# A change to a kernel

A Trainium2 kernel in raw Bass. Each change is traced through the code before it is run; then its result is given, and at the end why.

## The inputs

From the reference program:

~~~python
kernel_name = 'mk_flamingo_gated_d2_seqx_r4_a4b20e'
~~~

The reference program's inputs, by name, type and shape:

~~~text
x: float32 [16, 256, 256]
ctx_1024: float32 [16, 256, 256]
itok_BxSx2_0_63: int32 [16, 256, 2]
mask_Bx1xSxS2_ik1: int32 [16, 1, 256, 256]
g_xattn: float32 [2]
g_ffn: float32 [2]
L0_xattn_Wq: float32 [256, 256]
L0_xattn_bq: float32 [256]
L0_xattn_Wk: float32 [256, 256]
L0_xattn_bk: float32 [256]
L0_xattn_Wv: float32 [256, 256]
L0_xattn_bv: float32 [256]
L0_xattn_Wp: float32 [256, 256]
L0_xattn_bp: float32 [256]
L0_ffn_gate_w: float32 [8, 256]
L0_ffn_gate_bias: float32 [8]
L0_ffn_w1: float32 [8, 512, 256]
L0_ffn_w2: float32 [8, 256, 512]
L0_ffn_w3: float32 [8, 512, 256]
L0_ffn_sw1: float32 [512, 256]
L0_ffn_sw2: float32 [256, 512]
L0_ffn_sw3: float32 [512, 256]
L1_xattn_W_q: float32 [256, 1024]
L1_xattn_b_q: float32 [1024]
L1_xattn_W_k: float32 [256, 1024]
L1_xattn_b_k: float32 [1024]
L1_xattn_W_v: float32 [256, 1024]
L1_xattn_b_v: float32 [1024]
L1_xattn_W_o: float32 [1024, 256]
L1_xattn_b_o: float32 [256]
L1_ffn_clip_x: float32 [1]
L1_ffn_clip_down: float32 [1]
L1_ffn_w_gate: float32 [704, 256]
L1_ffn_w_up: float32 [704, 256]
L1_ffn_w_down: float32 [256, 704]
~~~

## The kernel

This version passes the check below. Parts that the changes do not touch are left out, as marked.

~~~python
import concourse.bass as bass
from concourse import mybir
from contextlib import ExitStack
import math
import numpy as np
F32 = mybir.dt.float32
F16 = mybir.dt.float16
BF16 = mybir.dt.bfloat16
I32 = mybir.dt.int32
U32 = mybir.dt.uint32
ACT = mybir.ActivationFunctionType
ALU = mybir.AluOpType
AX = mybir.AxisListType
B, S, D = 16, 256, 256
P = 128
TILES = B * S // P
KD = D // P
H = 16
# ... lines 19 to 21 left out
    def __init__(self, sem, per, start=1):
        self.sem, self.per, self.start = sem, per, start
    def wait(self, eng, b, k):
        eng.wait_ge(self.sem, b * self.per + k + self.start)
class Chain:
    def __init__(self, sem, per):
        self.sem, self.per = sem, per
# ... lines 29 to 36 left out
class Scope:
    taken = []
    def __init__(self, nc, ctx, tag):
        self.nc, self.ctx, self.tag = nc, ctx, tag
    def sb(self, name, shape, dt=F32):
        return self.ctx.enter_context(self.nc.sbuf_tensor(f"{self.tag}_{name}", shape, dt))
    def ps(self, name, shape, dt=F32):
        return self.ctx.enter_context(self.nc.psum_tensor(f"{self.tag}_{name}", shape, dt))
    def sem(self, name):
        sem = self.nc.alloc_semaphore(f"{self.tag}_{name}")
        Scope.taken.append(sem)
        return sem
    def counter(self, name, per, start=1):
        sig = Counter(self.sem(name), per, start)
        if start:
            self.nc.sync.sem_inc(sig.sem, start)
        return sig
    def chain(self, name, per):
        return Chain(self.sem(name), per)
def end_of_part(nc):
    nc.clear_and_free_semaphores(list(Scope.taken))
    Scope.taken.clear()
    nc.all_engine_barrier()
def three_products(nc, out, a_hi, a_lo, b_hi, b_lo, chunks):
    n = 0
    last = None
    for kt in range(chunks):
        for a, b in ((a_hi, b_hi), (a_hi, b_lo), (a_lo, b_hi)):
            last = nc.tensor.matmul(out, a(kt), b(kt), start=(n == 0), stop=(n == 3 * chunks - 1))
            n += 1
    return last
def setup_phase(nc, ctx, X, x_d, itok_d, g_x_d, g_f_d, consts):
# ... lines 69 to 86 left out
    with nc.Block() as block:
# ... lines 88 to 113 left out
        def _(dve):
# ... lines 115 to 123 left out
            link(nc.vector.tensor_scalar(turns[:], turns[:], ROUND, None, ALU.subtract))
# ... lines 125 to 142 left out
                link(nc.vector.tensor_copy(cv[:, :, :, i, :], cs[:]))
                link(nc.vector.tensor_scalar(sv[:, :, :, i, :], sn[:], 2.0 * i - 1.0, None, ALU.mult))
        @block.scalar
        def _(act):
            act.wait_ge(g_in, 32)
            nc.scalar.activation(gates[:], graw[:], ACT.Tanh)
# ... lines 149 to 157 stand in the diff
    r = s.sb("r", [P, TILES])
    stats_done, steps, var_ready, root_ready = s.sem("stats_done"), s.sem("steps"), s.sem("var_ready"), s.sem("root_ready")
# ... lines 160 to 169 stand in the diff
                ch.link(dve, ins)
            link(nc.vector.tensor_tensor(dm[:], st[:, :, 1], st[:, :, 4], ALU.subtract))
            link(nc.vector.tensor_tensor(mean[:], st[:, :, 1], st[:, :, 4], ALU.add))
            link(nc.vector.tensor_scalar(mean[:], mean[:], 0.5, None, ALU.mult))
            link(nc.vector.tensor_tensor(dm[:], dm[:], dm[:], ALU.mult))
            link(nc.vector.tensor_tensor(v[:], st[:, :, 2], st[:, :, 5], ALU.add))
            link(nc.vector.tensor_scalar(v[:], v[:], 1.0 / D, EPS, ALU.mult, ALU.add))
            link(nc.vector.scalar_tensor_tensor(v[:], dm[:], 0.25, v[:], ALU.mult, ALU.add))
            dve.sem_inc(var_ready, 1)
            dve.wait_ge(root_ready, 1)
            link(nc.vector.reciprocal(r[:], t[:]))
            link(nc.vector.tensor_tensor(dm[:], r[:], r[:], ALU.mult))
            link(nc.vector.tensor_tensor(dm[:], dm[:], v[:], ALU.mult))
            link(nc.vector.tensor_scalar(dm[:], dm[:], -0.5, 1.5, ALU.mult, ALU.add))
            link(nc.vector.tensor_tensor(rstd[:], r[:], dm[:], ALU.mult))
        @block.scalar
        def _(act):
            act.wait_ge(var_ready, 1)
# ... lines 188 to 214 stand in the diff
    def turn(n):
        for plan in plans:
            for do in plan.get(n, []):
                do()
    return [lambda n=n: turn(n) for n in range(turns)]
def pipeline(eng, front, back):
# ... lines 221 to 225 left out
                steps_back[k]()
    run(front(0, 0), [])
    with eng.Fori(0, B // 2 - 1) as i:
        b = i * 2
        run(front(b + 1, 1), back(b, 0))
# ... lines 231 to 237 stand in the diff
    W = {n: (s.sb(f"w{n}h", [P, KD * D], F16), s.sb(f"w{n}l", [P, KD * D], F16)) for n in "qkvp"}
    bias = s.sb("bias", [P, 4, D])
    with ExitStack() as c2:
        load_split(nc, c2, "w0", [(w_d[n].rearrange("(k p) n -> p k n", p=P), W[n][0][:], W[n][1][:]) for n in "qkvp"], KD * D)
    Wv = {n: tuple(t[:].rearrange("p (k n) -> p k n", k=KD) for t in W[n]) for n in "qkvp"}
    GW = 64
# ... lines 244 to 247 left out
    xn = s.sb("xn", [P, 2, D])
# ... lines 249 to 252 left out
    Qst, Kst = s.sb("Qst", [P, 2, H, GW]), s.sb("Kst", [P, 2, H, GW])
    Qst16 = s.sb("Qst16", [P, 2, H, GW], F16)
# ... lines 255 to 273 left out
    xn_ready, x_hi, x_lo = s.counter("xn_ready", 1), s.counter("x_hi", 1), s.counter("x_lo", 1)
# ... lines 275 to 283 left out
    o_ready, o_hi, o_lo, x_done = s.counter("o_ready", 2), s.counter("o_hi", 1), s.counter("o_lo", 1), s.counter("x_done", 1)
# ... lines 285 to 288 left out
    def front_order(steps, scores, last, ahead=[]):
# ... lines 290 to 294 left out
    with nc.Block() as block:
        @block.sync
        def _(sp):
            for i, n in enumerate("qkvp"):
                sp.dma_start(bias[:, i, :], bias_d[n].partition_broadcast(P)).then_inc(consts_in, 16)
            src = ctxT_d.rearrange("(k p) t -> p k t", p=P)
            with sp.Fori(0, B) as b:
                ctx_lo.wait(sp, b, 0)
                sp.dma_start(ctxin[:], src[:, :, bass.ts(b, S)]).then_inc(ctx_in.sem, 16)
        @block.gpsimd
        def _(pool):
# ... lines 306 to 312 left out
            with pool.Fori(0, B) as b:
                ctx_hi.wait(pool, b, 1)
                nc.gpsimd.tensor_tensor(cl[:], ctxin[:], ch[:], ALU.subtract).then_inc(ctx_lo.sem, 1)
        CLEARED = 14
        @block.tensor
        def _(pe):
# ... lines 319 to 325 left out
            def front(b, par):
# ... lines 327 to 332 left out
                def inputs():
                    xn_ready.wait(pe, b, 1)
# ... lines 335 to 376 left out
            def back(b, par):
# ... lines 378 to 398 left out
                def by_token():
                    pv_out.wait(pe, b, 4)
                    for j in range(2):
                        (x_done, o_ready)[j].wait(pe, b, j)
# ... lines 403 to 422 left out
        def _(act):
            act.wait_ge(cleared, CLEARED)
            def context_high(b, first):
# ... lines 426 to 428 left out
                nc.scalar.activation(ch[:], ctxin[:], ACT.Copy).then_inc(ctx_hi.sem, 1)
            def ahead(b):
                return [lambda: context_high(b + 1, False)] if not isinstance(b, int) or b < B - 1 else []
            def front(b, par):
                def inputs():
                    f_full.wait(act, b, 1)
                    nc.scalar.activation(xh[:].rearrange("p k t -> p (k t)"), pF[0][:], ACT.Copy).then_inc(x_hi.sem, 1)
# ... lines 436 to 442 left out
                def q32_copies():
                    for q in range(4):
                        f_full.wait(act, b, 11 + q)
                        nc.scalar.activation(Q32[par][:, 2 * q:2 * q + 2, :].rearrange("p a t -> p (a t)"), pF[q % 2][:],
                                             ACT.Copy).then_inc(q32_ready.sem, 1)
                return front_order([inputs, none, k_copies], None, q32_copies, ahead(b))
            def back(b, par):
# ... lines 450 to 454 left out
                def finish():
                    g_full.wait(act, b, 3)
                    nc.scalar.activation(oh[:].rearrange("p k t -> p (k t)"), pG[:], ACT.Copy).then_inc(o_hi.sem, 1)
# ... lines 458 to 461 left out
        def _(dve):
# ... lines 463 to 466 left out
            def normalised(b, first):
# ... lines 468 to 473 left out
                last.then_inc(xn_ready.sem, 1)
            def ahead(b):
                return [lambda: normalised(b + 1, False)] if not isinstance(b, int) or b < B - 1 else []
            def front(b, par):
# ... lines 478 to 493 left out
                def inputs():
                    front_steps.begin(b)
                    x_hi.wait(dve, b, 1)
                    nc.vector.tensor_tensor(xl[:].rearrange("p k t -> p (k t)"), pF[0][:], xh[:].rearrange("p k t -> p (k t)"),
                                            ALU.subtract).then_inc(x_lo.sem, 1)
# ... lines 499 to 529 left out
                def q16_copies():
                    for q in range(2):
                        f_full.wait(dve, b, 9 + q)
                        src = pF[q % 2][:].bitcast(F16)
                        for h in range(2):
                            last = nc.vector.tensor_copy(Q16[h][64 * h:64 * h + 64, 4 * q:4 * q + 4, :].rearrange("p a t -> p (a t)"),
                                                         src[64 * h:64 * h + 64, :])
# ... lines 537 to 547 left out
            def back(b, par):
# ... lines 549 to 553 left out
                def normalise():
                    back_steps.begin(b)
                    for j in range(2):
                        g_full.wait(dve, b, j + 1)
                        sums = pG[:].rearrange("p (h r) -> p h r", r=32)
                        back_steps.link(dve, nc.vector.reciprocal(rec[:, j, :], sums[:, :, dh]))
                        nc.vector.tensor_tensor(heads(O[:, j, :]), sums[:, :, 0:dh], rec[:, j:j + 1, :].rearrange("p a h -> p h a").broadcast_to([P, H, dh]),
                                                ALU.mult).then_inc(o_ready.sem, 1)
                def low():
                    o_hi.wait(dve, b, 1)
                    nc.vector.tensor_tensor(ol[:].rearrange("p k t -> p (k t)"), pG[:], oh[:].rearrange("p k t -> p (k t)"),
                                            ALU.subtract).then_inc(o_lo.sem, 1)
                def residual():
                    g_full.wait(dve, b, 4)
                    back_steps.link(dve, nc.vector.tensor_tensor(proj[:], pG[:].rearrange("p (t d) -> p t d", t=2),
                                                                 bias[:, 3:4, :].broadcast_to([P, 2, D]), ALU.add))
# ... lines 570 to 581 stand in the diff
    INNER = H * dh
    PAIRS = H // 2
    MASKED = -2.0 ** 40
    W = {n: (s.sb(f"w{n}h", [P, KD * INNER], F16), s.sb(f"w{n}l", [P, KD * INNER], F16)) for n in "qkvo"}
    with ExitStack() as c2:
        load_split(nc, c2, "w1", [(w_d[n].rearrange("(k p) n -> p k n", p=P), W[n][0][:], W[n][1][:]) for n in "qkvo"], KD * INNER)
# ... lines 588 to 593 left out
    xn = s.sb("xn", [P, 2, D])
# ... lines 595 to 622 left out
    xn_ready, x_hi, x_lo = s.counter("xn_ready", 1), s.counter("x_hi", 1), s.counter("x_lo", 1)
# ... lines 624 to 632 left out
    g_full, x_done = s.counter("g_full", 1), s.counter("x_done", 1)
# ... lines 634 to 636 left out
    def front_order(first, keys, values, queries, scores, last, more={}):
        def jobs(turns, job):
# ... lines 639 to 641 left out
    with nc.Block() as block:
        @block.sync
        def _(sp):
            sp.dma_start(bqk[:, 0, :], bias_d["q"]).then_inc(consts_in, 16)
            sp.dma_start(bqk[:, 1, :], bias_d["k"]).then_inc(consts_in, 16)
            sp.dma_start(bv[:], bias_d["v"].partition_broadcast(P)).then_inc(consts_in, 16)
            sp.dma_start(bo[:], bias_d["o"].partition_broadcast(P)).then_inc(consts_in, 16)
            src = ctxT_d.rearrange("(k p) t -> p k t", p=P)
            mq = mask_d.rearrange("(t p) k -> p t k", p=P)
            mk = maskT_d.rearrange("(t p) q -> p t q", p=P)
            with sp.Fori(0, B) as b:
                ctx_lo.wait(sp, b, 0)
                sp.dma_start(ctxin[:], src[:, :, bass.ts(b, S)]).then_inc(ctx_in.sem, 16)
                masks.wait(sp, b, 0)
                sp.dma_start(maskin[:, 0, :, :], mq[:, bass.ds(2 * b, 2), :]).then_inc(mask_in.sem, 16)
                sp.dma_start(maskin[:, 1, :, :], mk[:, bass.ds(2 * b, 2), :]).then_inc(mask_in.sem, 16)
        @block.gpsimd
        def _(pool):
# ... lines 660 to 668 left out
            def context_low(b):
                ctx_hi.wait(pool, b, 1)
                nc.gpsimd.tensor_tensor(cl[:], ctxin[:], ch[:], ALU.subtract).then_inc(ctx_lo.sem, 1)
# ... lines 672 to 675 left out
            def back(b, par):
                def low(p2):
                    o_hi.wait(pool, b, p2 + 1)
                    nc.gpsimd.tensor_tensor(ol[:, p2, :], ON[:, p2 % 2, :], oh[:, p2, :], ALU.subtract).then_inc(o_lo.sem, 1)
# ... lines 680 to 684 left out
        def _(pe):
            pe.wait_ge(cleared, CLEARED)
            def front(b, par):
# ... lines 688 to 694 left out
                def inputs():
                    xn_ready.wait(pe, b, 1)
# ... lines 697 to 736 left out
            def back(b, par):
                def negated():
                    neg_parts.wait(pe, b, 1)
                    x_done.wait(pe, b, 0)
# ... lines 741 to 757 left out
                def project(p2):
                    o_lo.wait(pe, b, p2 + 1)
                    for j in range(2):
                        ts = slice(j * P, (j + 1) * P)
# ... lines 762 to 787 left out
        def _(act):
            act.wait_ge(cleared, CLEARED)
            act.wait_ge(consts_in, 64)
            def context_high(b, first):
# ... lines 792 to 794 left out
                nc.scalar.activation(ch[:], ctxin[:], ACT.Copy).then_inc(ctx_hi.sem, 1)
            def ahead(b):
                return [lambda: context_high(b + 1, False)] if not isinstance(b, int) or b < B - 1 else []
            def front(b, par):
                def inputs():
                    f_full.wait(act, b, 1)
                    nc.scalar.activation(xh[:].rearrange("p k t -> p (k t)"), pF[0][:], ACT.Copy).then_inc(x_hi.sem, 1)
# ... lines 802 to 818 left out
            def back(b, par):
# ... lines 820 to 824 left out
                def evacuate(p2):
                    pv_full.wait(act, b, p2 + 1)
                    on_ready.wait(act, b, max(p2 - 1, 0))
                    nc.scalar.activation(OS[p2 % 2][:], pO[:], ACT.Copy).then_inc(pv_out.sem, 1)
                def high(p2):
                    on_ready.wait(act, b, p2 + 1)
                    if p2 == 0:
                        g_full.wait(act, b, 0)
                    nc.scalar.activation(oh[:, p2, :], ON[:, p2 % 2, :], ACT.Copy).then_inc(o_hi.sem, 1)
# ... lines 834 to 839 left out
        def _(dve):
            dve.wait_ge(cleared, CLEARED)
            dve.wait_ge(consts_in, 64)
            def normalised(b, first):
# ... lines 844 to 849 left out
                last.then_inc(xn_ready.sem, 1)
            def ahead(b):
                return [lambda: normalised(b + 1, False)] if not isinstance(b, int) or b < B - 1 else []
            def front(b, par):
                def inputs():
                    x_hi.wait(dve, b, 1)
                    nc.vector.tensor_tensor(xl[:].rearrange("p k t -> p (k t)"), pF[0][:], xh[:].rearrange("p k t -> p (k t)"),
                                            ALU.subtract).then_inc(x_lo.sem, 1)
# ... lines 858 to 861 left out
                def keys(q):
                    k_hi.wait(dve, b, q + 1)
                    for a in range(2):
                        p2 = 2 * q + a
                        for h in range(2):
                            r = slice(64 * h, 64 * h + 64)
                            last = nc.vector.scalar_tensor_tensor(KL[par][h][r, p2, :], pF[(1 + q) % 2][r, a * S:(a + 1) * S],
                                                                  bqk[r, 1, p2:p2 + 1], KH[par][h][r, p2, :], ALU.add, ALU.subtract)
# ... lines 870 to 875 left out
                def queries(q):
                    q_hi.wait(dve, b, q + 1)
                    for a in range(2):
                        p2 = 2 * q + a
                        last = nc.vector.scalar_tensor_tensor(QL[par][:, p2, :], pF[(9 + q) % 2][:, a * S:(a + 1) * S],
                                                              bqk[:, 0, p2:p2 + 1], QH[par][:, p2, :], ALU.add, ALU.subtract)
# ... lines 882 to 888 left out
                def negate():
# ... lines 890 to 893 left out
                    neg_steps.link(dve, nc.vector.tensor_tensor(nR[:], nM[:], NM[:, :, 0, :], ALU.subtract))
                    neg_steps.link(dve, nc.vector.tensor_copy(NM[:, :, 1, :], nR[:]))
                    nc.vector.tensor_tensor(NM[:, :, 2, :], nR[:], NM[:, :, 1, :], ALU.subtract).then_inc(neg_parts.sem, 1)
                    neg_steps.end()
                return front_order([inputs], keys, values, queries, maxima, [negate], {8: [make_masks, *ahead(b)]})
            def back(b, par):
# ... lines 900 to 911 left out
                    nc.vector.tensor_tensor(ON[:, p2 % 2, :], OS[p2 % 2][:, 0, :], R[:], ALU.mult).then_inc(on_ready.sem, 1)
                def finish():
                    g_full.wait(dve, b, 1)
                    back_steps.link(dve, nc.vector.tensor_tensor(proj[:], pG[:].rearrange("p (t d) -> p t d", t=2),
                                                                 bo[:].unsqueeze(1).broadcast_to([P, 2, D]), ALU.add))
# ... lines 917 to 922 stand in the diff
            pipeline(dve, front, back)
            x_done.wait(dve, B, 0)
NE, TOPK, F0 = 8, 2, 512
FK = F0 // P
SLOT_TILES = TOPK * TILES + NE
def moe_router(nc, ctx, X, mean, rstd, XT, gwh, gwl, rows_d, L, consts):
    s = Scope(nc, ctx, "mr")
    xn = [s.sb(f"xn{i}", [P, D]) for i in range(2)]
    row = [s.sb(f"row{i}", [P, 2, D], F16) for i in range(2)]
# ... lines 932 to 938 stand in the diff
        @block.sync
        def _(sp):
            with sp.Fori(0, TILES // 2) as i:
                for q in range(2):
                    t = 2 * i + q
                    lo_ready.wait(sp, t, 1)
                    sp.dma_start(rows[bass.ds(t, 1), :, :].rearrange("a p d -> (a p) d"), row[q][:].rearrange("p a d -> p (a d)"))\
                        .then_inc(stored[q].sem, 16)
            for q in range(2):
# ... lines 948 to 989 stand in the diff
    TE = [P, TILES, NE]
    gb = s.sb("gb", [P, NE])
    mx, sm = s.sb("mx", [P, TILES]), s.sb("sm", [P, TILES])
    sc, bi, tmp, cand = s.sb("sc", TE), s.sb("bi", TE), s.sb("tmp", TE), s.sb("cand", TE)
    oh = [s.sb(f"oh{k}", TE) for k in range(TOPK)]
    w = s.sb("w", [P, TOPK, TILES])
    picked = s.sb("picked", TE, BF16)
    eidx_i, eidx = s.sb("eidx_i", TE, I32), s.sb("eidx", TE)
    before, ones = s.sb("before", [P, P], BF16), s.sb("ones", [P, P], BF16)
# ... lines 999 to 1005 left out
    posf = s.sb("posf", [P, TOPK, TILES])
# ... lines 1007 to 1011 left out
    NB = 4
# ... lines 1013 to 1022 left out
    with nc.Block() as block:
        @block.sync
        def _(sp):
            sp.dma_start(gb[:], gb_d.partition_broadcast(P)).then_inc(gb_in, 16)
# ... lines 1027 to 1031 left out
        def _(pool):
# ... lines 1033 to 1044 left out
            def scatter(i, first):
                for q in range(NB):
# ... lines 1047 to 1050 left out
                    nc.gpsimd.tensor_copy(idx[q][:], POS[:, k, bass.ds(t, 1)]).then_inc(copied, 1)
                    nc.gpsimd.tensor_copy(val[q][:], tok[:, bass.ds(t, 1)]).then_inc(copied, 1)
# ... lines 1053 to 1060 left out
            for q in range(NB):
                scattered[q].wait(pool, TILES * TOPK // NB, 0)
# ... lines 1063 to 1076 left out
        def _(dve):
# ... lines 1078 to 1089 left out
            V.tensor_tensor(tmp[:], L[:], over_e(mx[:]), ALU.subtract).then_inc(exp_in, 1)
# ... lines 1091 to 1113 left out
            src, n = tot, 0
            for sh in (1, 2, 4, 8, 16):
# ... lines 1116 to 1118 left out
                src, n = dst, n + 1
# ... lines 1120 to 1136 left out
            V.tensor_copy(POS[:], posf[:]).then_inc(pos_ready, 1)
# ... lines 1138 to 1149 left out
    for st in range(n - 3, n):
        step(st, st % 4, lambda d: (st + d) // 4, False, st == n - 1)
def mlp_phase(nc, ctx, tag, n, X, XT, W1, W3, W2, consts, routed):
# ... lines 1153 to 1162 left out
    if routed:
        IDS, ETAB, rows_d, y_d = routed
# ... lines 1165 to 1168 left out
        pX = s.ps("pX", [P, 2, KD, P], F16)
        idx_ready = s.counter("idx_ready", 1)
        gathered = [s.counter(f"gathered{i}", 16, start=0) for i in range(4)]
        stored = [s.counter(f"stored{i}", 16) for i in range(4)]
        xt_full, xt_ready = s.counter("xt_full", 1), s.counter("xt_ready", 1)
    with nc.Block() as block:
        if routed:
            @block.gpsimd
            def _(pool):
                def gather(st, q):
                    nc.gpsimd.tensor_copy(idx[q][:], IDS[:, bass.ds(st, 1)]).then_inc(idx_ready.sem, 1)
# ... lines 1180 to 1186 left out
                with pool.Fori(1, n // 4) as i:
                    for q in range(4):
                        xt_full.wait(pool, i * 4, q - 3)
                        gather(i * 4 + q, q)
            @block.sync
            def _(sp):
                yv = y_d.rearrange("(s p) d -> s p d", p=P)
                with sp.Fori(0, n // 4) as i:
                    for q in range(4):
                        st = i * 4 + q
                        y_out.wait(sp, st, 1)
                        sp.dma_start(yv[bass.ds(st, 1), :, :].rearrange("a p d -> (a p) d"), yb[q][:]).then_inc(stored[q].sem, 16)
                for q in range(4):
                    stored[q].wait(sp, n // 4, 0)
        @block.tensor
        def _(pe):
            def xt_transposes(st, q, it):
                gathered[q].wait(pe, it, 16)
                xt_ready.wait(pe, st, 0)
# ... lines 1206 to 1208 left out
                last.then_inc(xt_full.sem, 1)
# ... lines 1210 to 1220 left out
            def step(st, q, turn, first, last_one):
                if routed:
# ... lines 1223 to 1226 left out
                    xt_ready.wait(pe, st, 1)
                    src = xt[q % 2]
# ... lines 1229 to 1247 left out
        def _(act):
            def step(st, q, turn, first, last_one):
# ... lines 1250 to 1253 left out
                nc.scalar.activation(hh[:].rearrange("p k t -> p (k t)"), pH[:], ACT.Copy).then_inc(hh_ready.sem, 1)
            steps_of(act, n, step)
        @block.vector
        def _(dve):
            def xt_copy(st, q):
                xt_full.wait(dve, st, 1)
                nc.vector.tensor_copy(xt[q % 2][:], pX[:]).then_inc(xt_ready.sem, 1)
            def result(st, q, it):
                y_full.wait(dve, st, 1)
                if routed:
                    stored[q].wait(dve, it, 0)
                    nc.vector.tensor_copy(yb[q][:], pY[:]).then_inc(y_out.sem, 1)
                else:
                    x = X[:, bass.ds(st, 1), :].rearrange("p a d -> p (a d)")
                    nc.vector.scalar_tensor_tensor(x, pY[:], gates[:, 2:3], x, ALU.mult, ALU.add).then_inc(y_out.sem, 1)
            def step(st, q, turn, first, last_one):
                if routed:
                    if first:
# ... lines 1272 to 1279 left out
                if not first:
                    result(st - 1, (q - 1) % 4, turn(-1))
                hh_ready.wait(dve, st, 1)
                nc.vector.tensor_tensor(hl[:].rearrange("p k t -> p (k t)"), pH[:], hh[:].rearrange("p k t -> p (k t)"),
                                        ALU.subtract).then_inc(hl_ready.sem, 1)
                if last_one:
# ... lines 1286 to 1292 stand in the diff
    y = [s.sb(f"y{i}", [P, D]) for i in range(NB)]
    idx_ready = s.sem("idx_ready")
    gathered = [s.counter(f"gathered{i}", 16, start=0) for i in range(NB)]
    added = s.counter("added", NB)
    with nc.Block() as block:
        @block.gpsimd
        def _(pool):
            with pool.Fori(0, TILES * TOPK // NB) as i:
                added.wait(pool, i, 0)
                for q in range(NB):
                    nc.gpsimd.tensor_copy(idx[q][:], POS[:, q % TOPK, bass.ds(i * (NB // TOPK) + q // TOPK, 1)]).then_inc(idx_ready, 1)
                pool.wait_ge(idx_ready, (i + 1) * NB)
                nc.gpsimd.nop(nofuse=True)
                for q in range(NB):
                    nc.gpsimd.indirect_dma_start(out=y[q][:], out_offset=None, in_=y_d,
                                                 in_offset=bass.IndirectOffsetOnAxis(ap=idx[q][:], axis=0)).then_inc(gathered[q].sem, 16)
        @block.vector
        def _(dve):
            with dve.Fori(0, TILES * TOPK // NB) as i:
                for q in range(NB):
                    t = i * (NB // TOPK) + q // TOPK
                    x = X[:, bass.ds(t, 1), :].rearrange("p a d -> p (a d)")
# ... lines 1315 to 1322 stand in the diff
         for n in ("w1", "w3", "w2")}
    gw = [s.sb(f"gw{part}", [P, KD, NE], F16) for part in "hl"]
    XT = s.sb("XT", [P, 2, KD, TILES * P], F16)
    L = s.sb("L", [P, TILES, NE])
    POS = s.sb("POS", [P, TOPK, TILES], U32)
    GW = s.sb("GW", [P, TOPK, TILES])
    ETAB = s.sb("ETAB", [1, SLOT_TILES], I32)
    IDS = s.sb("IDS", [P, SLOT_TILES], U32)
    flat = "p k n -> p (k n)"
    with ExitStack() as c2:
        load_split(nc, c2, "wg", [(gw_d.rearrange("(k p) n -> p k n", p=P), gw[0][:].rearrange(flat), gw[1][:].rearrange(flat))], KD * NE)
    with ExitStack() as c2:
        jobs = [(w_d[n][e].rearrange("(k p) n -> p k n", p=P), W[n][0][:, e, :, :].rearrange(flat), W[n][1][:, e, :, :].rearrange(flat))
                for n in ("w1", "w3", "w2") for e in range(NE + 1)]
        load_split(nc, c2, "we", jobs, KD * F0)
    with ExitStack() as c2:
        moe_router(nc, c2, X, mean, rstd, XT, gw[0], gw[1], rows_d, L, consts)
    with ExitStack() as c2:
        moe_route(nc, c2, L, gb_d, consts[7], consts, slots_d, POS, GW, ETAB, IDS)
    for tag, n, routed in (("ms", TILES, None), ("me", SLOT_TILES, (IDS, ETAB, rows_d, y_d))):
# ... lines 1343 to 1349 stand in the diff
BLK = 512
QMAX = 127.0
def quant_weights(nc, ctx, wg_d, wu_d, wd_d, WG, WU, WD, sg, su, WDS, consts):
    ident, identb = consts[0], consts[2]
    s = Scope(nc, ctx, "qw")
# ... lines 1355 to 1365 left out
    loaded, padded, steps, ready, full, out = (s.sem(x) for x in ("loaded", "padded", "steps", "ready", "full", "out"))
    with nc.Block() as block:
        @block.sync
        def _(sp):
            for n, src in ((0, wg_d), (1, wu_d)):
                sp.dma_start(nat[n][:, 0:IT - 1, :], src[0:(IT - 1) * P, :].rearrange("(m p) d -> p m d", p=P)).then_inc(loaded, 16)
                sp.wait_ge(padded, n + 1)
                sp.dma_start(nat[n][0:LASTROWS, IT - 1, :], src[(IT - 1) * P:I1, :]).then_inc(loaded, 16)
            sp.dma_start(natd[:], wd_d.rearrange("(k p) i -> p k i", p=P)).then_inc(loaded, 16)
# ... lines 1375 to 1380 left out
        def _(dve):
# ... lines 1382 to 1384 left out
            dve.wait_ge(loaded, 80)
            for src, m, r, sc, dst, cols in ((nat[0], mx[0], rv[0], sg, q[0], IT), (nat[1], mx[1], rv[1], su, q[1], IT),
                                             (natd, mxd, rvd, mxd, qd, KD)):
                ch.link(dve, V.tensor_reduce(m[:], src[:], AX.X, ALU.max, apply_absolute_value=True))
                ch.link(dve, V.tensor_scalar(sc[:], m[:], 1.0 / QMAX, None, ALU.mult))
                ch.link(dve, V.reciprocal(r[:], sc[:]))
                for i in range(cols):
                    ch.link(dve, V.tensor_scalar(src[:, i, :], src[:, i, :], r[:, i:i + 1], QMAX, ALU.mult, ALU.min))
                ch.link(dve, V.tensor_scalar(src[:], src[:], -QMAX - 1.0, ROUND, ALU.max, ALU.add))
                V.tensor_scalar(dst[:], src[:], ROUND, None, ALU.subtract).then_inc(ready, 1)
# ... lines 1395 to 1422 left out
        def _(act):
            n = 0
            for W in (WG, WU):
                for m0 in (0, 4):
                    w = min(4, IT - m0)
                    act.wait_ge(full, n + 1)
                    nc.scalar.activation(W[:, :, m0 * P:(m0 + w) * P], pW[n % 2][:, :, 0:w * P], ACT.Copy).then_inc(out, 1)
# ... lines 1430 to 1440 left out
def ffn1(nc, ctx, X, mean, rstd, w_d, clip_d, out_d, consts):
# ... lines 1442 to 1456 left out
    def scale_steps(name, which, col):
        row, top = s.sb(f"{name}row", [1, P]), s.sb(f"{name}top", [1, 1])
        pR, pB = s.ps(f"{name}pR", [1, P]), s.ps(f"{name}pB", [P, 1])
        col_ready, row_full, top_ready, all_full, st = (s.sem(f"{name}{x}") for x in ("col", "rowf", "topr", "allf", "st"))
# ... lines 1461 to 1475 left out
    with ExitStack() as c2:
# ... lines 1477 to 1480 left out
        pX = [s2.ps(f"pX{i}", [P, KD, BLK], BF16) for i in range(2)]
        clip_in, xn_done, m_done, sig_in, sig_out, sig_done = (s2.sem(x) for x in ("clip_in", "xn_done", "m_done", "sig_in", "sig_out", "sig_done"))
        scale_done, ones_ready, rounded = s2.sem("scale_done"), s2.sem("ones_ready"), s2.counter("rounded", 2)
        q_ready, xt_full, xt_out = s2.counter("q_ready", 1), s2.counter("xt_full", 1), s2.counter("xt_out", 1)
        keep = s.ctx
        s.ctx = c2
        col_ready, scale_pe, scale_dve = scale_steps("a", 0, mcol[:])
        s.ctx = keep
        with nc.Block() as block:
# ... lines 1490 to 1497 left out
            def _(act):
                act.wait_ge(clip_in, 32)
                nc.scalar.activation(sig[:], clip[:], ACT.Exp, scale=-1.0).then_inc(sig_out, 1)
                with act.Fori(0, NBLK // 2) as i:
                    for q in range(2):
                        n = i * 2 + q
                        rounded.wait(act, n, 2)
                        xt_full.wait(act, i * 2, 0)
# ... lines 1506 to 1508 left out
                        xt_full.wait(act, n, 1)
                        nc.scalar.activation(XQT[:, :, bass.ts(n, BLK)], pX[q][:], ACT.Copy).then_inc(xt_out.sem, 1)
            @block.vector
            def _(dve):
                V = nc.vector
                with dve.Fori(0, TILES) as t:
                    V.tensor_scalar(XN[:, bass.ds(t, 1), :].rearrange("p a d -> p (a d)"), X[:, bass.ds(t, 1), :].rearrange("p a d -> p (a d)"),
                                    mean[:, bass.ds(t, 1)], rstd[:, bass.ds(t, 1)], ALU.subtract, ALU.mult).then_inc(xn_done, 1)
# ... lines 1517 to 1531 left out
            def _(pe):
                pe.wait_ge(ones_ready, 1)
                scale_pe(pe)
                with pe.Fori(0, NBLK // 2) as i:
                    for q in range(2):
# ... lines 1537 to 1542 left out
                        last.then_inc(xt_full.sem, 1)
# ... lines 1544 to 1596 left out
    with ExitStack() as c2:
# ... lines 1598 to 1604 left out
        stored = s2.sem("stored")
        keep = s.ctx
        s.ctx = c2
        col_ready, scale_pe, scale_dve = scale_steps("b", 1, hcol[:])
        s.ctx = keep
        with nc.Block() as block:
            @block.vector
            def _(dve):
# ... lines 1613 to 1623 left out
                def results(n):
                    for half in range(2):
# ... lines 1626 to 1630 left out
                        x = X[:, bass.ds(n * 4 + 2 * half, 2), :].rearrange("p t d -> p (t d)")
                        V.tensor_tensor(x, x, y[:].rearrange("p t d -> p (t d)"), ALU.add).then_inc(y_out.sem, 1)
                round_block(0)
                with dve.Fori(0, NBLK - 1) as n:
# ... lines 1635 to 1638 left out
            def _(act):
                with act.Fori(0, NBLK // 2) as i:
                    for q in range(2):
# ... lines 1642 to 1644 left out
                        nc.scalar.activation(HQ[q][:].rearrange("p m t -> p (m t)"), HT[:, bass.ds(n, 1), :, :].rearrange("p a m t -> p (a m t)"),
                                             ACT.Copy, bias=-ROUND).then_inc(hq_ready.sem, 1)
            @block.tensor
            def _(pe):
                scale_pe(pe)
                with pe.Fori(0, NBLK // 2) as i:
# ... lines 1651 to 1663 left out
            def _(sp):
                ov = out_d.rearrange("(t p) d -> p t d", p=P)
                with sp.Fori(0, NBLK) as n:
                    y_out.wait(sp, n, 2)
                    sp.dma_start(ov[:, bass.ds(n * 4, 4), :], X[:, bass.ds(n * 4, 4), :]).then_inc(stored, 16)
                sp.wait_ge(stored, 16 * NBLK)
def network(nc, out_d, scratch, x_d, ctxT_d, itok_d, mask_d, maskT_d, g_x_d, g_f_d, w0, b0, wm, gate_w_d, gate_b_d, w1, b1, wf, clip_d):
    with ExitStack() as ctx:
        s = Scope(nc, ctx, "g")
# ... lines 1673 to 1698 stand in the diff
    import concourse.bacc as bacc
    from concourse.bass_utils import run_bass_kernel_spmd as run
    nc = bacc.Bacc("TRN2", target_bir_lowering=False, num_devices=1)
    arrays = {}
    def given(name, a):
        arrays[name] = np.ascontiguousarray(a)
        return nc.dram_tensor(name, arrays[name].shape, mybir.dt.from_np(arrays[name].dtype), kind="ExternalInput").ap()
# ... lines 1706 to 1712 left out
    w0 = {n: given(f"w0{n}", v[f"L0_xattn_W{n}"].T) for n in "qkvp"}
    b0 = {n: given(f"b0{n}", v[f"L0_xattn_b{n}"]) for n in "qkvp"}
    wm = {}
    for n in ("w1", "w3", "w2"):
        routed = given(f"m{n}", v[f"L0_ffn_{n}"].transpose(0, 2, 1))
        shared = given(f"ms{n}", v[f"L0_ffn_s{n}"].T)
        wm[n] = [routed[e, :, :] for e in range(NE)] + [shared]
    gate_w, gate_b = given("gate_w", v["L0_ffn_gate_w"].T), given("gate_bias", v["L0_ffn_gate_bias"])
    w1 = {n: given(f"w1{n}", v[f"L1_xattn_W_{n}"]) for n in "qkvo"}
    b1 = {n: given(f"b1{n}", v[f"L1_xattn_b_{n}"].reshape(H // 2, P).T if n in "qk" else v[f"L1_xattn_b_{n}"]) for n in "qkvo"}
    wf = {n[0]: given(f"wf{n}", v[f"L1_ffn_w_{n}"]) for n in ("gate", "up", "down")}
    clip = (given("clip_x", v["L1_ffn_clip_x"]), given("clip_down", v["L1_ffn_clip_down"]))
    scratch = (nc.dram_tensor("rows", [B * S, 2 * D], F16, kind="Internal").ap(),
               nc.dram_tensor("slots", [SLOT_TILES * P, 1], F32, kind="Internal").ap(),
               nc.dram_tensor("ys", [SLOT_TILES * P, D], F32, kind="Internal").ap())
    out = nc.dram_tensor("out", [B * S, D], F32, kind="ExternalOutput").ap()
    network(nc, out, scratch, x, ctxT, itok, mask, maskT, g_x, g_f, w0, b0, wm, gate_w, gate_b, w1, b1, wf, clip)
    r = run(nc, [arrays], core_ids=[0])
    return r.results[0]["out"].reshape(B, S, D)
~~~

## The check

Each version is built for the chip and then run in the instruction-level simulator with its race detector on. The run must end, and the outputs must be finite and agree with the reference within bounds. A version can fail by a data race, a semaphore race, a deadlock, NaN or inf, wrong values, a read of memory that it has not written, or a refusal by the build. The simulator fills memory that was never written with NaN and refuses most reads of bytes that still belong to an earlier tile. The race detector takes semaphore waits and drains, with what follows from them, as order. Queue order serves between TensorE's matmuls and transposes, except in the row-tile case below; on another engine it does not order a compute instruction's write after an earlier compute instruction's read, whatever the distance. It also counts as data races, when nothing orders them, two engines on one PSUM bank and 32-partition quadrant, reads included; two matmuls from different row tiles of one tiling mode into one bank and quadrant; and two Pool instructions in which different Q7 cores both read or both write the same 16 partitions, the cores being counted from each operand's start partition. A wait on an engine's compute instruction covers its earlier compute instructions. Most reads of SBUF or PSUM bytes last written under another tensor's name are refused, padding included.

## Change 1, to the kernel above

~~~diff
--- before.py
+++ after.py
@@ -149,9 +149,10 @@
             act.wait_ge(reduced, 1)
             nc.scalar.activation(sn[:], red[:], ACT.Sin).then_inc(sin_ready, 1)
             nc.scalar.activation(cs[:], mag[:], ACT.Sin).then_inc(sin_ready, 1)
-def layernorm_stats(nc, ctx, tag, X, mean, rstd):
+def tile_stats(nc, X, st, t):
+    return nc.vector.bn_stats(st[:, bass.ds(t, 1), :].rearrange("p a s -> p (a s)"), X[:, bass.ds(t, 1), :].rearrange("p a d -> p (a d)"))
+def layernorm_stats(nc, ctx, tag, X, st, mean, rstd, whole=False):
     s = Scope(nc, ctx, tag)
-    st = s.sb("st", [P, TILES, 6])
     dm = s.sb("dm", [P, TILES])
     v = s.sb("v", [P, TILES])
     t = s.sb("t", [P, TILES])
@@ -160,10 +161,12 @@
     with nc.Block() as block:
         @block.vector
         def _(dve):
-            with dve.Fori(0, TILES) as i:
-                nc.vector.bn_stats(st[:, bass.ds(i, 1), :].rearrange("p a s -> p (a s)"),
-                                   X[:, bass.ds(i, 1), :].rearrange("p a d -> p (a d)")).then_inc(stats_done, 1)
-            dve.wait_ge(stats_done, TILES)
+            if whole:
+                with dve.Fori(0, TILES // 4) as i:
+                    for u in range(4):
+                        last = tile_stats(nc, X, st, i * 4 + u)
+                    last.then_inc(stats_done, 1)
+                dve.wait_ge(stats_done, TILES // 4)
             ch = Chain(steps, 0)
             ch.begin(0)
             def link(ins):
@@ -188,27 +191,28 @@
             nc.scalar.activation(t[:], v[:], ACT.Sqrt).then_inc(root_ready, 1)
 def load_split(nc, ctx, tag, jobs, width):
     s = Scope(nc, ctx, tag)
-    stage = [s.sb(f"stage{i}", [P, width]) for i in range(2)]
-    loaded = [s.sem(f"loaded{i}") for i in range(2)]
+    NS = min(len(jobs), 4)
+    stage = [s.sb(f"stage{i}", [P, width]) for i in range(NS)]
+    loaded = [s.sem(f"loaded{i}") for i in range(NS)]
     hi_ready, lo_ready = s.sem("hi_ready"), s.sem("lo_ready")
     with nc.Block() as block:
         @block.sync
         def _(sp):
             for n, (src, hi, lo) in enumerate(jobs):
-                if n >= 2:
-                    sp.wait_ge(lo_ready, n - 1)
-                sp.dma_start(stage[n % 2][:, 0:width].rearrange("p (a b) -> p a b", a=src.shape[1]), src)\
-                    .then_inc(loaded[n % 2], 16)
+                if n >= NS:
+                    sp.wait_ge(lo_ready, n - NS + 1)
+                sp.dma_start(stage[n % NS][:, 0:width].rearrange("p (a b) -> p a b", a=src.shape[1]), src)\
+                    .then_inc(loaded[n % NS], 16)
         @block.scalar
         def _(act):
             for n, (src, hi, lo) in enumerate(jobs):
-                act.wait_ge(loaded[n % 2], 16 * (n // 2 + 1))
-                nc.scalar.activation(hi, stage[n % 2][:], ACT.Copy).then_inc(hi_ready, 1)
+                act.wait_ge(loaded[n % NS], 16 * (n // NS + 1))
+                nc.scalar.activation(hi, stage[n % NS][:], ACT.Copy).then_inc(hi_ready, 1)
         @block.vector
         def _(dve):
             for n, (src, hi, lo) in enumerate(jobs):
                 dve.wait_ge(hi_ready, n + 1)
-                nc.vector.tensor_tensor(lo, stage[n % 2][:], hi, ALU.subtract).then_inc(lo_ready, 1)
+                nc.vector.tensor_tensor(lo, stage[n % NS][:], hi, ALU.subtract).then_inc(lo_ready, 1)
 def none():
     pass
 def spread(turns, *plans):
@@ -231,7 +235,7 @@
         run(front(b + 2, 0), back(b + 1, 1))
     run(front(B - 1, 1), back(B - 2, 0))
     run([], back(B - 1, 1))
-def attention0(nc, ctx, X, mean, rstd, ctxT_d, w_d, bias_d, consts):
+def attention0(nc, ctx, X, st, mean, rstd, ctxT_d, w_d, bias_d, consts):
     ident, ident16, identb, is0, not0, cosT, sinT, gates = consts
     s = Scope(nc, ctx, "a0")
     dh = D // H
@@ -570,12 +574,15 @@
                     xb = X[:, bass.ds(2 * b, 2), :].rearrange("p t d -> p (t d)")
                     nc.vector.scalar_tensor_tensor(xb, proj[:].rearrange("p t d -> p (t d)"), gates[:, 0:1], xb, ALU.mult, ALU.add)\
                         .then_inc(x_done.sem, 1)
+                    x_done.wait(dve, b, 1)
+                    for j in range(2):
+                        tile_stats(nc, X, st, 2 * b + j)
                     back_steps.end()
                 return back_order(None, out, 0, [normalise, low, residual])
             normalised(0, True)
             pipeline(dve, front, back)
             x_done.wait(dve, B, 0)
-def attention1(nc, ctx, X, mean, rstd, ctxT_d, mask_d, maskT_d, w_d, bias_d, consts):
+def attention1(nc, ctx, X, st, mean, rstd, ctxT_d, mask_d, maskT_d, w_d, bias_d, consts):
     ident, ident16, identb, is0, not0, cosT, sinT, gates = consts
     s = Scope(nc, ctx, "a1")
     dh = 64
@@ -917,6 +924,9 @@
                     xb = X[:, bass.ds(2 * b, 2), :].rearrange("p t d -> p (t d)")
                     nc.vector.scalar_tensor_tensor(xb, proj[:].rearrange("p t d -> p (t d)"), gates[:, 1:2], xb, ALU.mult, ALU.add)\
                         .then_inc(x_done.sem, 1)
+                    x_done.wait(dve, b, 1)
+                    for j in range(2):
+                        tile_stats(nc, X, st, 2 * b + j)
                     back_steps.end()
                 return spread(18, {0: [negated]}, {PV[p2] + 1: [lambda p2=p2: out(p2)] for p2 in range(PAIRS)}, {17: [finish]})
             normalised(0, True)
@@ -932,7 +942,7 @@
     pX = [s.ps(f"pX{i}", [P, 2, KD, P], F16) for i in range(2)]
     pL = [s.ps(f"pL{i}", [P, NE]) for i in range(2)]
     xn_ready, hi_ready, lo_ready = s.counter("xn_ready", 1), s.counter("hi_ready", 1), s.counter("lo_ready", 1)
-    xt_full, xt_ready, l_full, l_out = s.counter("xt_full", 1), s.counter("xt_ready", 1), s.counter("l_full", 1), s.counter("l_out", 1)
+    xt_full, xt_ready, l_full, l_out = s.counter("xt_full", 1), s.counter("xt_ready", 1), s.counter("l_full", 1), s.counter("l_out", 1, start=2)
     stored = [s.counter(f"stored{i}", 16) for i in range(2)]
     rows = rows_d.rearrange("(t p) d -> t p d", p=P)
     with nc.Block() as block:
@@ -948,42 +958,71 @@
                 stored[q].wait(sp, TILES // 2, 0)
         @block.vector
         def _(dve):
-            with dve.Fori(0, TILES // 2) as i:
-                for q in range(2):
-                    t = 2 * i + q
-                    lo_ready.wait(dve, t, 0)
-                    nc.vector.tensor_scalar(xn[q][:], X[:, bass.ds(t, 1), :].rearrange("p a d -> p (a d)"),
-                                            mean[:, bass.ds(t, 1)], rstd[:, bass.ds(t, 1)], ALU.subtract, ALU.mult)\
-                        .then_inc(xn_ready.sem, 1)
-                    hi_ready.wait(dve, t, 1)
-                    nc.vector.tensor_tensor(row[q][:, 1, :], xn[q][:], row[q][:, 0, :], ALU.subtract).then_inc(lo_ready.sem, 1)
-                    xt_full.wait(dve, t, 1)
-                    nc.vector.tensor_copy(XT[:, :, :, bass.ts(t, P)], pX[q][:]).then_inc(xt_ready.sem, 1)
+            def normalise(t, q):
+                lo_ready.wait(dve, t, -1)
+                nc.vector.tensor_scalar(xn[q][:], X[:, bass.ds(t, 1), :].rearrange("p a d -> p (a d)"),
+                                        mean[:, bass.ds(t, 1)], rstd[:, bass.ds(t, 1)], ALU.subtract, ALU.mult)\
+                    .then_inc(xn_ready.sem, 1)
+            def low(t, q):
+                hi_ready.wait(dve, t, 1)
+                nc.vector.tensor_tensor(row[q][:, 1, :], xn[q][:], row[q][:, 0, :], ALU.subtract).then_inc(lo_ready.sem, 1)
+            def keep(t, q):
+                xt_full.wait(dve, t, 1)
+                nc.vector.tensor_copy(XT[:, :, :, bass.ts(t, P)], pX[q][:]).then_inc(xt_ready.sem, 1)
+            normalise(0, 0)
+            normalise(1, 1)
+            low(0, 0)
+            with dve.Fori(0, TILES // 2 - 1) as i:
+                for u in (1, 2):
+                    t, q = i * 2 + u, u % 2
+                    normalise(t + 1, 1 - q)
+                    low(t, q)
+                    keep(t - 1, 1 - q)
+            low(TILES - 1, 1)
+            keep(TILES - 2, 0)
+            keep(TILES - 1, 1)
         @block.scalar
         def _(act):
-            with act.Fori(0, TILES // 2) as i:
+            def high(t, q, pair):
+                xn_ready.wait(act, t, 1)
+                if pair is not None:
+                    stored[q].wait(act, pair, 0)
+                    xt_full.wait(act, t, -1)
+                nc.scalar.activation(row[q][:, 0, :], xn[q][:], ACT.Copy).then_inc(hi_ready.sem, 1)
+            def logits(t, q):
+                l_full.wait(act, t, 1)
+                nc.scalar.activation(L[:, bass.ds(t, 1), :].rearrange("p a e -> p (a e)"), pL[q][:], ACT.Copy).then_inc(l_out.sem, 1)
+            high(0, 0, None)
+            high(1, 1, None)
+            with act.Fori(0, TILES // 2 - 1) as i:
                 for q in range(2):
-                    t = 2 * i + q
-                    xn_ready.wait(act, t, 1)
-                    stored[q].wait(act, i, 0)
-                    xt_full.wait(act, t, 0)
-                    nc.scalar.activation(row[q][:, 0, :], xn[q][:], ACT.Copy).then_inc(hi_ready.sem, 1)
-                    l_full.wait(act, t, 1)
-                    nc.scalar.activation(L[:, bass.ds(t, 1), :].rearrange("p a e -> p (a e)"), pL[q][:], ACT.Copy).then_inc(l_out.sem, 1)
+                    high(i * 2 + 2 + q, q, i + 1)
+                    logits(i * 2 + q, q)
+            logits(TILES - 2, 0)
+            logits(TILES - 1, 1)
         @block.tensor
         def _(pe):
-            with pe.Fori(0, TILES // 2) as i:
-                for q in range(2):
-                    t = 2 * i + q
-                    lo_ready.wait(pe, t, 1)
-                    for part in range(2):
-                        for kt in range(KD):
-                            last = nc.tensor.transpose(pX[q][:, part, kt, :], row[q][:, part, kt * P:(kt + 1) * P], consts[1][:])
-                    last.then_inc(xt_full.sem, 1)
-                    xt_ready.wait(pe, t, 1)
-                    l_out.wait(pe, t, 0)
-                    three_products(nc, pL[q][:], lambda kt: XT[:, 0, kt, bass.ts(t, P)], lambda kt: XT[:, 1, kt, bass.ts(t, P)],
-                                   lambda kt: gwh[:, kt, :], lambda kt: gwl[:, kt, :], KD).then_inc(l_full.sem, 1)
+            def transposes(t, q):
+                lo_ready.wait(pe, t, 1)
+                xt_ready.wait(pe, t, -1)
+                for part in range(2):
+                    for kt in range(KD):
+                        last = nc.tensor.transpose(pX[q][:, part, kt, :], row[q][:, part, kt * P:(kt + 1) * P], consts[1][:])
+                last.then_inc(xt_full.sem, 1)
+            def logits(t, q):
+                xt_ready.wait(pe, t, 1)
+                l_out.wait(pe, t, -1)
+                three_products(nc, pL[q][:], lambda kt: XT[:, 0, kt, bass.ts(t, P)], lambda kt: XT[:, 1, kt, bass.ts(t, P)],
+                               lambda kt: gwh[:, kt, :], lambda kt: gwl[:, kt, :], KD).then_inc(l_full.sem, 1)
+            transposes(0, 0)
+            with pe.Fori(0, TILES // 2 - 1) as i:
+                for u in (1, 2):
+                    t, q = i * 2 + u, u % 2
+                    transposes(t, q)
+                    logits(t - 1, 1 - q)
+            transposes(TILES - 1, 1)
+            logits(TILES - 2, 0)
+            logits(TILES - 1, 1)
 def moe_route(nc, ctx, L, gb_d, gates, consts, slots_d, POS, GW, ETAB, IDS):
     ident = consts[0]
     s = Scope(nc, ctx, "rt")
@@ -1286,7 +1325,7 @@
                     result(st, q, turn(0))
             steps_of(dve, n, step)
             y_out.wait(dve, n, 0)
-def moe_combine(nc, ctx, X, POS, GW, y_d):
+def moe_combine(nc, ctx, X, st, POS, GW, y_d):
     s = Scope(nc, ctx, "mc")
     NB = 8
     idx = [s.sb(f"idx{i}", [P, 1], U32) for i in range(NB)]
@@ -1315,8 +1354,11 @@
                     gathered[q].wait(dve, i, 16)
                     added.wait(dve, i, q)
                     nc.vector.scalar_tensor_tensor(x, y[q][:], GW[:, q % TOPK, bass.ds(t, 1)], x, ALU.mult, ALU.add).then_inc(added.sem, 1)
+                    if q % TOPK == TOPK - 1:
+                        added.wait(dve, i, q + 1)
+                        tile_stats(nc, X, st, t)
             added.wait(dve, TILES * TOPK // NB, 0)
-def moe(nc, ctx, X, mean, rstd, w_d, gw_d, gb_d, consts, scratch):
+def moe(nc, ctx, X, st, mean, rstd, w_d, gw_d, gb_d, consts, scratch):
     rows_d, slots_d, y_d = scratch
     s = Scope(nc, ctx, "mo")
     W = {n: tuple(s.sb(f"{n}{part}", [P, NE + 1, FK if n == "w2" else KD, D if n == "w2" else F0], F16) for part in "hl")
@@ -1343,7 +1385,7 @@
         with ExitStack() as c2:
             mlp_phase(nc, c2, tag, n, X, XT, W["w1"], W["w3"], W["w2"], consts, routed)
     with ExitStack() as c2:
-        moe_combine(nc, c2, X, POS, GW, y_d)
+        moe_combine(nc, c2, X, st, POS, GW, y_d)
 I1 = 704
 IT = -(-I1 // P)
 LASTROWS = I1 - (IT - 1) * P
@@ -1673,26 +1715,26 @@
         X = s.sb("X", [P, TILES, D])
         consts = (s.sb("ident", [P, P]), s.sb("ident16", [P, P], F16), s.sb("identb", [P, P], BF16), s.sb("is0", [P, 1]),
                   s.sb("not0", [P, 1]), s.sb("cosT", [P, TILES, H]), s.sb("sinT", [P, TILES, H]), s.sb("gates", [P, 4]))
-        mean, rstd = s.sb("mean", [P, TILES]), s.sb("rstd", [P, TILES])
+        st, mean, rstd = s.sb("st", [P, TILES, 6]), s.sb("mean", [P, TILES]), s.sb("rstd", [P, TILES])
         with ExitStack() as c2:
             setup_phase(nc, c2, X, x_d, itok_d, g_x_d, g_f_d, consts)
         with ExitStack() as c2:
-            layernorm_stats(nc, c2, "l0", X, mean, rstd)
+            layernorm_stats(nc, c2, "l0", X, st, mean, rstd, whole=True)
         with ExitStack() as c2:
-            attention0(nc, c2, X, mean, rstd, ctxT_d, w0, b0, consts)
+            attention0(nc, c2, X, st, mean, rstd, ctxT_d, w0, b0, consts)
         end_of_part(nc)
         with ExitStack() as c2:
-            layernorm_stats(nc, c2, "l1", X, mean, rstd)
+            layernorm_stats(nc, c2, "l1", X, st, mean, rstd)
         with ExitStack() as c2:
-            moe(nc, c2, X, mean, rstd, wm, gate_w_d, gate_b_d, consts, scratch)
+            moe(nc, c2, X, st, mean, rstd, wm, gate_w_d, gate_b_d, consts, scratch)
         end_of_part(nc)
         with ExitStack() as c2:
-            layernorm_stats(nc, c2, "l2", X, mean, rstd)
+            layernorm_stats(nc, c2, "l2", X, st, mean, rstd)
         with ExitStack() as c2:
-            attention1(nc, c2, X, mean, rstd, ctxT_d, mask_d, maskT_d, w1, b1, consts)
+            attention1(nc, c2, X, st, mean, rstd, ctxT_d, mask_d, maskT_d, w1, b1, consts)
         end_of_part(nc)
         with ExitStack() as c2:
-            layernorm_stats(nc, c2, "l3", X, mean, rstd)
+            layernorm_stats(nc, c2, "l3", X, st, mean, rstd)
         with ExitStack() as c2:
             ffn1(nc, c2, X, mean, rstd, wf, clip_d, out_d, consts)
 def kernel(**inputs):
~~~

### Trace

1. Inventory, in diff order.
 - `tile_stats` is new. `layernorm_stats` takes `st` from outside, and its bn_stats loop runs only if `whole`, four tiles per trip with one increment.
 - `load_split` goes from 2 stages to `NS = min(len(jobs), 4)`, with `stage`, `loaded` and the `lo_ready` wait renumbered.
 - `attention0` and `attention1` gain `x_done.wait(dve, b, 1)` and two `tile_stats` after the residual add.
 - The router gets `l_out` start=2, and its DVE, ACT and PE loops are software-pipelined over `xn`, `row`, `pX`, `pL`.
 - `moe_combine` gains a wait and `tile_stats` on each odd q.
 - `network` allocates `st` [P,32,6] once and passes it on.

2. `whole=True`. TILES = 4096/128 = 32, so `Fori(0, 8)` covers tiles 0..3, then 4..7, up to 28..31. `last` is the fourth bn_stats and gives 8 increments, against `dve.wait_ge(stats_done, TILES // 4)` = 8. A wait on an engine's compute instruction covers its earlier compute instructions, so all 32 rows are visible to the next reads.

3. `whole=False`: who wrote `st`, and is it ordered? attention0's `back(b)` writes tiles 2b and 2b+1 for b = 0..15, so all 32 rows are fresh. The final bn_stats carry no increment, and the trailing `x_done.wait(dve, B, 0)` does not cover them. Between them and the first read of `st` lie the end of the Block and `nc.all_engine_barrier()` in `end_of_part`. `load_split`'s last `lo` write has no waiter inside its Block either, yet matmuls read it in a later one. The Block boundary carries order between phases in this program, and the stats are covered by that boundary plus the barrier.

4. X inside the residual. The `scalar_tensor_tensor` writes `xb` and increments `x_done` (per 1, start 1). `x_done.wait(dve, b, 1)` means ≥ b+2: for b=0 it is 2 = initial 1 + one add; for b=15 it is 17. The Trainium skill says the Vector pipeline flush alone does not make a same-engine read-after-write safe; this semaphore wait does. The waiter's own add is already issued, so it cannot block for ever. No later instruction of the phase writes those X tiles. `back_steps.end()` receives no additional link, so the chain's count stays the same.

5. `moe_combine`. `added` has per 8, start 1. After q=1 of i=0 the wait is ≥ 0+2+1 = 3, which is the initial 1 plus two adds. After q=7 it is 9. Tile t = 4i + q//2 has both top-2 additions by then, and i runs 0..7, so 32 tiles are covered. Pool's `added.wait(pool, i, 0)` keeps its meaning.

6. `load_split`, NS=4. Job 4 waits `lo_ready` ≥ 1, so job 0's subtraction, the last reader of stage 0, is complete; ACT's read came before it through `hi_ready`. ACT waits `loaded[0]` ≥ 32 for job 4. With 27 jobs, job 26 uses stage 2, waits `lo_ready` ≥ 23 and `loaded[2]` ≥ 112 (seventh load). With one job NS=1, and the wait is never reached. Each load has its own stage and semaphore in flight.

7. Space at its tightest printed point, inside `moe`: W is 6 × 18432 = 110592; XT 32768; X 32768; consts about 5150; the small tables about 3200 with `st` 768. That is about 184500 bytes. Four 4096-byte stages make about 200900, under about 212,800 by some 12 KB. In attention1 the stages are 32 KiB beside 32 KiB of W and 32 KiB of X, before the work buffers exist, so there is room.

8. Router, DVE. `normalise(0,0)` waits lo ≥ 0; `normalise(1,1)` waits ≥ 1; `low(0,0)` waits hi ≥ 2. Trip i=0, u=1: `normalise(2,0)` waits lo ≥ 2, so `low(0)` has finished with `xn[0]`, and `high(0)` had finished before it. Then `low(1,1)` and `keep(0,0)` with xt_full ≥ 2. u=2: `normalise(3,1)` waits lo ≥ 3. Last trip i=14, u=2: normalise 31, low 30, keep 29; the tail does low 31, keep 30, keep 31. Every tile occurs once.

9. Router, `row`. `high(2,0,1)` waits `stored[0]` ≥ 17, the first store, and xt_full ≥ 2, transposes(0). `low(2)` rewrites the low half after hi ≥ 4, so it inherits both orders. For t=31, pair 15 gives stored[1] ≥ 241 = 1 + 15·16, and xt_full ≥ 31 means transposes(29) done.

10. Router, PE. transposes(t) waits lo ≥ t+2 and xt_ready ≥ t, so `keep(t-2)` freed `pX[q]`. logits(t) waits xt_ready ≥ t+2. `l_out.wait(pe, t, -1)` with start 2 means ≥ t+1, that is t-1 evacuations, so `pL[q]` of t-2 is out. Order T0, T1, L0, T2, L1 … T30, L29, T31, L30, L31 covers all.

11. Does the new order deadlock? ACT runs H0 H1 H2 G0 H3 G1 and so on. H3 follows G0, which needs L0, which follows T1, which needs low(1); low(1) needs only H1. keep(0) follows low(1) and needs T0. low(3) needs H3 and T1. Each edge points to earlier work; at the end low(31), T31, G31 drain likewise.

12. Start increments: wait ≥ 0 orders nothing against sync's initial `sem_inc`. ACT's xn ≥ 2 could only be met early by N0 plus N1, but N1 waits lo ≥ 1, and sync raises `lo_ready` after `xn_ready`. T1 waits xt_ready ≥ 1, raised after `xt_full`. No count can be met by the wrong pair.

13. PSUM overlap is new: PE writes `pX[1]` (1 KiB) while DVE may read `pX[0]`, and PE writes `pL[1]` (32 bytes) while ACT may read `pL[0]`. The old loops ran these one after another. The Trainium skill makes bank × quadrant the unit of collision, whatever the columns, so this hinges on whether separate `psum_tensor` allocations take separate banks. No printed line states that placement. `mlp_phase` has 1 KiB `pX` beside other accumulators, but its pipeline lines are left out. No shared bank can be shown.

14. Weighing: counts, order, space and coverage close by the lines above. The riskiest new access is the overlapped use of `pX`/`pL`; slot reuse closes by `xt_ready.wait(pe, t, -1)` and `l_out.wait(pe, t, -1)`, while neighbouring-bank placement stays unproved. A pass is forecast, with a bank conflict as the main alternative.

Verdict before the run: it passes the check (chance of passing: 75 in 100).

### Result

The version failed with a semaphore race.

~~~text
SemaphoreRace: PE (I-3372) waits for semaphore $117 mr_xt_ready >= 1, which can be met by SP (I-3176) (incremented it to 1) and also by DVE (I-3249) (incremented it to 2): on hardware the wait may pass after either.
~~~

## Trying a fix

PE's wait for `mr_xt_ready` >= 1 is `xt_ready.wait(pe, t, -1)` at t=1, introduced by the change: 1 - 1 + start 1 = 1. SP's start increment should meet it. DVE's first `keep` may increment the same semaphore concurrently: it needs `xt_full` >= 2, from SP's earlier start and T0. T0's wait is >= 0, so nothing orders `keep(0)` after SP's start of `xt_ready`. It could supply the first count itself. The increment is ordered after neither PE's wait nor the counted one. A repair can order it after SP's start while keeping T1 free of `keep(0)`. Start 2 makes T0 wait for >= 1 and T1 for >= 2. Dropping T1's wait would leave T1's `xt_full` increment unordered with its start. `l_out` already starts at 2; no other printed router counter repeats the slip.

~~~diff
--- before.py
+++ after.py
@@ -943,5 +943,5 @@
     pL = [s.ps(f"pL{i}", [P, NE]) for i in range(2)]
     xn_ready, hi_ready, lo_ready = s.counter("xn_ready", 1), s.counter("hi_ready", 1), s.counter("lo_ready", 1)
-    xt_full, xt_ready, l_full, l_out = s.counter("xt_full", 1), s.counter("xt_ready", 1), s.counter("l_full", 1), s.counter("l_out", 1, start=2)
+    xt_full, xt_ready, l_full, l_out = s.counter("xt_full", 1), s.counter("xt_ready", 1, start=2), s.counter("l_full", 1), s.counter("l_out", 1, start=2)
     stored = [s.counter(f"stored{i}", 16) for i in range(2)]
     rows = rows_d.rearrange("(t p) d -> t p d", p=P)
~~~

T0 now waits for SP's start, and `keep(0)` follows T0, so its increment comes after the one that T1's wait counts. Transposes wait for t+1, which still means t-1 copies; logits wait for t+3, meaning t+1 copies. T0 and T1 need only the start, so no deadlock arises. T0 also follows SP's earlier `xt_full` start. Space is unchanged. The main remaining risk is a PSUM bank shared by the `pX` or `pL` pair, which this race may have hidden. Chance of passing: 79 in 100.

The patched version passed the check.

The run confirms that start 2 on `xt_ready` removes the race and leaves no second fault for the check; it was not run on a chip. The patch cures the fault with real order: transposes(0) now waits for SP's start. The price is that one wait, while T1 still runs free of `keep(0)` and the pipelining stays. That dropping T1's wait would leave another race was argued, not run.

## Why change 1 failed

The deciding rule is the checker's, as the settled points of semaphore order give it: an increment that a wait did not count but that could stand in for one that it counted is safe only when it is ordered after the wait, or after the increments that the wait counted.

Before the change, PE's first wait on `xt_ready` was `xt_ready.wait(pe, t, 1)`, which at t = 0 needed both the start and the first copy, so neither could stand in for the other.

By the code, this wait harms no chip: it guards the first use of `pX[1]`, which needs nothing, and logits(0) asks for a count of 2, which the first copy is always part of, whichever other increment makes it up. Only the checker objects here.

The trace in hindsight. Step 12 reached the very wait: "T1 waits xt_ready ≥ 1, raised after `xt_full`. No count can be met by the wrong pair." The first sentence holds, and it keeps T0 plus T1 from standing in for the start in a wait for `xt_full` ≥ 2. The second is false for the wait on `xt_ready` itself, where the order on SP points the other way: seeing `xt_full` ≥ 2 does not show that the later `xt_ready` start has landed. Listing the increments that could bring `xt_ready` to 1 would have shown it. The `xn_ready` case in the same step has a reason that does not carry over: there N1, the increment that could come early, first waits on `lo_ready` ≥ 1, a start that SP raises after `xn_ready`'s, and `keep(0, 0)` waits for no start that SP raises after `xt_ready`'s.

Step 14 repeats the slip where it counts order as closed.

Step 13's doubt about banks is settled for the checker: the patched version keeps the same `pX` and `pL` overlap and passes.

To carry over. When a pipelining change lowers a wait to the value that a counter's start increment supplies, list every increment that can reach that value first, and check that each of the others is ordered after the start increment or after the wait.
